# Mixture-of-experts layer with iterated local attention and grouped top-4 routing

A Trainium2 kernel in raw Bass, and a series of changes to it. Each change is traced through the code, then its result is given.

Five engine programs run side by side and are ordered by counted semaphores. `x_sb` holds 32 tiles of 128 tokens; attention updates tile 0, and a router picks four experts for each token. For each of tiles 1 to 31 the scalar engine writes four normalised copies into rows of `xg`, the vector engine adds pair numbers in column `D`, and the GPSIMD queue scatters the rows to `slots_dram` by indirect DMA. `PLAN` drives the tensor, scalar and vector engines through shared, dense and expert steps, with alternating PSUM banks and SBUF slots. Expert results are scattered to `pairs_dram`, loaded again and summed with their weights into `x_sb`, which is stored to `out`.

## The inputs

The reference program's inputs, by name, type and shape:

~~~text
L0_attn_x: float32 [8, 512, 256]
L0_attn_qw: float32 [256, 256]
L0_attn_qb: float32 [256]
L0_attn_kw: float32 [256, 256]
L0_attn_vw: float32 [256, 256]
L0_attn_vb: float32 [256]
L0_attn_ow: float32 [256, 256]
L0_attn_ob: float32 [256]
L0_attn_lna_w: float32 [256]
L0_attn_lnb_w: float32 [256]
L0_attn_lnc_w: float32 [16]
L0_attn_lnd_w: float32 [16]
L0_attn_lqw: float32 [16, 16]
L0_attn_lqb: float32 [16]
L0_attn_lkw: float32 [16, 16]
L0_attn_lkb: float32 [16]
L0_attn_lvw: float32 [16, 16]
L0_attn_lvb: float32 [16]
L0_ffn_router_weight: float32 [32, 256]
L0_ffn_router_bias: float32 [32]
L0_ffn_gate_w: float32 [32, 128, 256]
L0_ffn_up_w: float32 [32, 128, 256]
L0_ffn_down_w: float32 [32, 256, 128]
L0_ffn_shared_gate_w: float32 [256, 256]
L0_ffn_shared_up_w: float32 [256, 256]
L0_ffn_shared_down_w: float32 [256, 256]
~~~

## The kernel

This version passes the check below. Parts that the changes do not touch are left out, as marked.

~~~python
from contextlib import ExitStack
import numpy as np
import concourse.bass as bass
from concourse import mybir
F32 = mybir.dt.float32
BF16 = mybir.dt.bfloat16
I32 = mybir.dt.int32
U16 = mybir.dt.uint16
U32 = mybir.dt.uint32
ALU = mybir.AluOpType
ACT = mybir.ActivationFunctionType
AX = mybir.AxisListType
P = 128
BATCH, CTX, D = 8, 512, 256
HEADS, HD = 16, 16
ROWS = 16
TOKENS = BATCH * CTX
TT = TOKENS // P
REST = (CTX - ROWS) // ROWS
E, I, TOPK = 32, 128, 4
GROUPS, GSIZE, TOPG = 4, 8, 2
PAIRS = TOKENS * TOPK
KC = D // P
EPS = 1e-5
MASKED = -1e30
ITERATIONS = 3
DIFF_LIMIT, DIFF_FACTOR = 0.01, 0.1
ROUTE_SCALE = 2.5
SLOT_TILES = 156
assert (PAIRS - P * TOPK + E * (P - 1)) // P <= SLOT_TILES
GROUPS_OF_TILES = [(1, 9), (9, 17), (17, 25), (25, 32)]
POOL_GROUPS = [2, 3]
OUT_GROUPS = [(1, 9), (9, 17), (17, 25), (25, 28), (28, 30), (30, 32)]
LOADS = 8
N_MASKS = 20
N_CONSTS = 25
FIXED = 134
PART = 11
LATER = [(a, a + PART) for a in range(FIXED, SLOT_TILES, PART)]
assert LATER[-1][1] == SLOT_TILES
WEIGHT_PARTS = 2 * TOPK + 2
SHARED_FIRST = 4
PLAN = [("shared", t) for t in range(1, 1 + SHARED_FIRST)]
# ... lines 44 to 46 left out
LAST_DENSE = len(PLAN) - 1
PLAN += [("expert", u) for u in range(FIXED)]
STEPS = len(PLAN)
FIRST_EXPERT = STEPS - FIXED
def plan_step(s):
    return PLAN[s] if s < STEPS else ("expert", FIXED + s - STEPS)
def has_turn(s):
    kind, n = plan_step(s)
    return kind == "expert" or kind == "shared" and n > 0
TURNS = [0]
for _s in range(STEPS):
    TURNS.append(TURNS[-1] + has_turn(_s))
def turn_of(s):
    return TURNS[s] if s <= STEPS else TURNS[STEPS] + s - STEPS
STEP_OF_TURN = {turn_of(s): s for s in range(STEPS + SLOT_TILES - FIXED) if has_turn(s)}
def shared_count(t):
    return [n for kind, n in PLAN if kind == "shared"].index(t) + 1
MOVES = 3
RING = MOVES * TOPK
ROW = D + 1
BLANKS = 26
OUTS = 8
EIDS = 4
ATT_STEPS = 4 + 6 * ITERATIONS - 1 + 2
LOGIT_STEPS = [4 + 6 * it + 2 for it in range(ITERATIONS)]
TILES_AT = [0, 0, 8, 8, 8, 7] + [0] * (ATT_STEPS - 6)
ROUTED_AT = 5
assert sum(TILES_AT) == TT - 1 and TILES_AT[ROUTED_AT]
ROOTS = [1, 1, GROUPS_OF_TILES[0], GROUPS_OF_TILES[1], HEADS, GROUPS_OF_TILES[2], GROUPS_OF_TILES[3],
         *[HEADS] * ITERATIONS, 1]
ROW_PARTS = [("lna", D), ("lnb", D), ("ob", D), ("lqb", HD), ("lkb", HD), ("lvb", HD), ("lnc", HD),
             ("lnd", HD), ("bias", E)]
ROW_AT = {}
for _name, _n in ROW_PARTS:
    ROW_AT[_name] = (sum(n for _, n in ROW_PARTS[:len(ROW_AT)]), _n)
ROW_LEN = sum(n for _, n in ROW_PARTS)
def wait_if(eng, sem, count):
    if count > 0:
        eng.wait_ge(sem, count)
def used_parts(eng, slots, part):
    for a, b in LATER:
        with eng.If(slots > a * P):
            part(a, b)
def build_program(nc, x, qkvo, gate_up, down, sh_gate_up, sh_down, router, rows, cols, local, out,
                  tokens_dram, pairs_dram):
    ctx = ExitStack()
    with ctx:
        def sb(name, shape, dt=F32):
            return ctx.enter_context(nc.sbuf_tensor(name, shape, dt))
        def sem(name):
            return ctx.enter_context(nc.semaphore(name))
        two_banks = [ctx.enter_context(nc.psum_tensor(f"two_banks{i}", [P, 2, 512], F32)) for i in range(4)]
# ... lines 99 to 104 left out
        slots_dram = nc.dram_tensor("slots_dram", (SLOT_TILES * P, ROW), F32).ap()
# ... lines 106 to 125 left out
        def row(name):
            a, n = ROW_AT[name]
            return row_sb[:, a:a + n]
# ... lines 129 to 131 left out
        def piece(k, n=1):
            return scratch[:, k * TT * E:(k + n) * TT * E]
# ... lines 134 to 150 left out
        def lb(k, n=1):
            return loopb[:, k * D:(k + n) * D]
# ... lines 153 to 237 left out
        stored = sem("stored")
        turn_ps = [bank[0][:, 0:D].rearrange("p (c t) -> p c t", c=KC),
                   bank[1][:, 0:D].rearrange("p (c t) -> p c t", c=KC)]
        diff_ps = bank[1][:, D:D + 1]
        logit_ps = [bank[2], bank[3]]
        att_ps = bank[4:8]
        dense_ps = bank[7][:, 0:D]
        def y_ps(s):
            kind, n = plan_step(s)
            return bank[6 + n % 2 if kind == "expert" else 6][:, 0:D]
        gate_up_ps = [bank[2 + r].rearrange("p (m k i) -> p m k i", m=2, k=2) for r in range(2)]
        x_rest = x[:, ROWS:CTX, :].rearrange("b (q j) d -> q b (j d)", j=REST)
        out_rest = out[:, ROWS:CTX, :].rearrange("b (q j) d -> q b (j d)", j=REST)
# ... lines 251 to 255 left out
        def _(sp):
            sp.dma_start(x_sb[:, 0, :], x[:, 0:ROWS, :]).then_inc(att_x_in, 16)
            sp.dma_start(row_sb[:, :], rows.to_broadcast([P, ROW_LEN])).then_inc(small_in, 16)
            sp.dma_start(rt_w[:, :, :], router).then_inc(small_in, 16)
            for g, (a, b) in enumerate(GROUPS_OF_TILES):
                sp.dma_start(x_sb[:, a:b, :].rearrange("p j d -> p (j d)"),
                             x_rest[:, :, (a - 1) * D:(b - 1) * D]).then_inc(x_in[g], 16)
            sp.dma_start(sgu_w[:, :, :, :], sh_gate_up).then_inc(shared_w_in, 16)
            sp.dma_start(sdn_w[:, :, :], sh_down).then_inc(shared_w_in, 16)
            sp.wait_ge(blank_made, 2)
            for u in range(0, SLOT_TILES, BLANKS):
                sp.dma_start(slot_tiles[:, u:u + BLANKS, :],
                             blank[:, :].unsqueeze(1).to_broadcast([P, BLANKS, ROW])).then_inc(blanked, 16)
            for m in range(4):
                e = slice(8 * m, 8 * m + 8)
                sp.dma_start(gu_w[:, e], gate_up[:, e]).then_inc(expert_w_in, 16)
            sp.wait_ge(norm_ready, len(GROUPS_OF_TILES) + 1)
            for m in range(4):
                e = slice(8 * m, 8 * m + 8)
                sp.dma_start(dn_w[:, e], down[:, e]).then_inc(expert_w_in, 16)
            def load_tile(u):
                if u >= RING:
                    sp.wait_ge(x_turned, turn_of(FIRST_EXPERT + u - RING) + 1)
                    sp.wait_ge(scattered[(u - RING) % OUTS], 16 * ((u - RING) // OUTS + 1))
                sp.dma_start(xg[:, u % RING, 0:ROW], slot_tiles[:, u, :]).then_inc(xg_in[u % RING], 16)
            for r in range(RING):
                sp.wait_ge(moved[r], 16 * len(range(r, (TT - 1) * TOPK, RING)))
            sp.wait_ge(x_turned, turn_of(FIRST_EXPERT))
            for u in range(FIXED):
                load_tile(u)
                if u == RING:
                    sp.wait_ge(dense_added, 1)
                    sp.dma_start(out[:, 0:ROWS, :], x_sb[:, 0, :]).then_inc(stored, 16)
            for k in range(OUTS):
                sp.wait_ge(scattered[k], 16 * len(range(k, FIXED, OUTS)))
            def part(a, b):
                for u in range(a, b):
                    load_tile(u)
# ... lines 294 to 297 left out
            def store(a, b):
                sp.dma_start(out_rest[:, :, (a - 1) * D:(b - 1) * D],
                             x_sb[:, a:b, :].rearrange("p j d -> p (j d)")).then_inc(stored, 16)
            for n in range(TT - 1):
                if n >= LOADS:
# ... lines 303 to 308 left out
            for a, b in OUT_GROUPS:
                if b - 1 > TT - 1 - LOADS:
                    sp.wait_ge(tile_summed, b - 1)
                    store(a, b)
            sp.wait_ge(stored, 16 * (1 + len(OUT_GROUPS)))
        @block.gpsimd
        def _(pool):
            made = [0]
            def const(ins):
                made[0] += 1
                ins.then_inc(consts_made, 1)
                pool.wait_ge(consts_made, made[0])
# ... lines 321 to 325 left out
            def inverse_root(what):
                rstds[0] += 1
                pool.wait_ge(var_ready, rstds[0])
                if what == HEADS:
                    pool.tensor_tensor(hst[:, 3, :], hst[:, 2, :], half[:, 0:HEADS], ALU.pow).then_inc(rstd_ready, 1)
                else:
                    a, b = (0, 1) if what == 1 else what
                    pool.tensor_tensor(rstd[:, a:b], var_e[:, a:b], half[:, a:b], ALU.pow).then_inc(rstd_ready, 1)
            const(pool.memset(ones_f[:, :], 1.0))
            const(pool.memset(ones_b[:, :], 1.0))
# ... lines 336 to 360 left out
            const(pool.affine_select(lower[:, :], ones_b[:, :], [[1, P]], ALU.is_gt, 0.0, base=0,
                                     channel_multiplier=-1))
            assert made[0] == N_CONSTS
            for what in ROOTS[2:]:
                inverse_root(what)
                if what in GROUPS_OF_TILES[0:2]:
                    g = POOL_GROUPS[GROUPS_OF_TILES.index(what)]
                    a, b = GROUPS_OF_TILES[g]
                    pool.wait_ge(small_in, 32)
                    pool.wait_ge(x_in[g], 16)
                    pool.tensor_tensor(x_sb[:, a:b, :], x_sb[:, a:b, :],
                                       row("ob").unsqueeze(1).to_broadcast([P, b - a, D]),
                                       ALU.add).then_inc(bias_added, 1)
            pool.wait_ge(places_ready, 1)
            for k in range(TOPK // 2, TOPK):
                pool.tensor_tensor(work[:, k - 1, E:], hot_b[:, k, 1:].rearrange("p t e -> p (t e)"), sel[:, E:],
                                   ALU.mult).then_inc(places_hot, 1)
            pool.wait_ge(slots_ready, 1)
            pool.wait_ge(blanked, 16 * (SLOT_TILES // BLANKS))
            for n in range(TT - 1):
                pool.wait_ge(ids_set, n + 1)
                for k in range(TOPK):
                    r = n % MOVES * TOPK + k
                    pool.wait_ge(staged, n * TOPK + k + 1)
                    at = (n + 1) * TOPK + k
                    pool.indirect_dma_start(out=slots_dram,
                                            out_offset=bass.IndirectOffsetOnAxis(ap=slot_i[:, at:at + 1], axis=0),
                                            in_=xg[:, r, 0:ROW], in_offset=None).then_inc(moved[r], 16)
            def scatter(u):
                pool.wait_ge(y_ready, u + 1)
                pool.indirect_dma_start(out=pairs_dram,
                                        out_offset=bass.IndirectOffsetOnAxis(
                                            ap=xg[:, u % RING, D:ROW].bitcast(I32), axis=0),
                                        in_=yb[u % OUTS], in_offset=None, bounds_check=PAIRS - 1,
                                        oob_is_err=False).then_inc(scattered[u % OUTS], 16)
            for u in range(FIXED):
                scatter(u)
            pool.wait_ge(tables_ready, 1)
            slots = pool.value_load(used[0:1, 0:1], min_val=0, max_val=SLOT_TILES * P)
            def part(a, b):
                for u in range(a, b):
                    scatter(u)
                for k in range(OUTS):
                    pool.wait_ge(scattered[k], 16 * len(range(k, b, OUTS)))
            used_parts(pool, slots, part)
            pool.sem_inc(parts_scattered, 1)
        @block.scalar
        def _(act):
# ... lines 409 to 411 left out
            def normalise(n, t):
                if n >= 4:
                    act.wait_ge(xn_turned, n - 3)
                act.activation(xn[:, n % 4, :], x_sb[:, t, :], ACT.Identity, bias=shift[:, t:t + 1],
                               scale=rstd[:, t:t + 1]).then_inc(xn_ready, 1)
            def keep_turned(n):
                act.wait_ge(xn_turned, n + 1)
                if n >= 2:
                    act.wait_ge(logits_done, n - 1)
                act.activation(xnT[:, n % 2], turn_ps[n % 2], ACT.Copy).then_inc(xnT_ready, 1)
            def scores(a, b):
                for h in range(2):
                    lo, hi = max(a, 16 * h), min(b, 16 * h + 16)
                    if lo < hi:
                        act.activation(sc3[:, lo:hi, :], logit_ps[h][:, (lo - 16 * h) * E:(hi - 16 * h) * E]
                                       .rearrange("p (t e) -> p t e", e=E), ACT.Sigmoid).then_inc(scores_done, 1)
            def load_table(function):
                act.activation(table_out[:, :], half[:, 0:1], function)
            act.wait_ge(consts_made, 1)
            n = exps = 0
            for step, tiles in enumerate(TILES_AT):
                for _ in range(tiles):
                    t = tile_order[n]
                    for g, (a, b) in enumerate(GROUPS_OF_TILES):
                        if t == a:
                            act.wait_ge(norm_ready, g + 1)
# ... lines 438 to 446 left out
                if step in LOGIT_STEPS:
                    act.wait_ge(att_exp, 2 * exps + 1)
                    act.activation(prob, prob, ACT.Exp, scale=float(HD) ** -0.5).then_inc(att_exp, 1)
                    exps += 1
                if step + 1 in LOGIT_STEPS:
                    act.wait_ge(att_pe, step + 1)
                    act.activation(at_T[:, :, :].rearrange("p c t -> p (c t)"), att_ps[1][:, 0:D], ACT.Copy
                                   ).then_inc(att_ready, 1)
                if step - 1 in LOGIT_STEPS:
                    act.wait_ge(att_pe, step + 1)
                    act.activation(probT[:, :, :].rearrange("p j t -> p (j t)"), att_ps[3][:, :], ACT.Copy
                                   ).then_inc(att_ready, 1)
            load_table(ACT.Sigmoid)
            act.wait_ge(norm_ready, len(GROUPS_OF_TILES) + 1)
            normalise(n, 0)
            keep_turned(n)
            act.wait_ge(logits_done, TT)
            scores(0, 1)
            def stage(n):
                t = n + 1
                if n >= MOVES:
                    act.wait_ge(x_turned, turn_of(PLAN.index(("shared", t - MOVES))) + 1)
                for k in range(TOPK):
                    r = n % MOVES * TOPK + k
                    if n >= MOVES:
                        act.wait_ge(moved[r], 16 * (n // MOVES))
                    act.activation(xg[:, r, 0:D], x_sb[:, t, :], ACT.Identity, bias=shift[:, t:t + 1],
                                   scale=rstd[:, t:t + 1]).then_inc(staged, 1)
            act.wait_ge(slots_ready, 1)
            for n in range(MOVES - 1):
                stage(n)
            load_table(ACT.Silu)
            def keep_x(s):
                if has_turn(s):
                    j = turn_of(s)
                    act.wait_ge(x_turned, j + 1)
                    if j >= 2:
                        act.wait_ge(gu_done, STEP_OF_TURN[j - 2] + 1)
                    act.activation(xT[:, j % 2], turn_ps[j % 2], ACT.Copy).then_inc(xT_ready, 1)
            def gate(s):
                act.wait_ge(gu_done, s + 1)
                wait_if(act, hid_ready, s - 1)
                if plan_step(s)[0] == "shared":
                    ins = act.activation(silu[:, s % 2].rearrange("p (m i) -> p m i", m=2), gate_up_ps[s % 2][:, :, 0, :],
                                         ACT.Silu)
                else:
                    ins = act.activation(silu[:, s % 2, 0:I], bank[2 + s % 2][:, 0:I], ACT.Silu)
                ins.then_inc(silu_done, 1)
            def keep_y(s):
                kind, u = plan_step(s)
                if kind == "expert":
                    act.wait_ge(y_done, s + 1)
                    wait_if(act, scattered[u % OUTS], 16 * (u // OUTS))
                    act.activation(yb[u % OUTS], y_ps(s), ACT.Copy).then_inc(y_ready, 1)
            def steps_of(a, end):
                keep_x(a)
                keep_x(a + 1)
                for s in range(a, end):
                    gate(s)
                    kind, t = plan_step(s)
                    if kind == "shared" and 0 < t <= TT - MOVES:
                        stage(t - 1 + MOVES - 1)
                    if s + 2 < end:
                        keep_x(s + 2)
                    if s > a + 1:
                        keep_y(s - 2)
                for s in range(end - 2, end):
                    keep_y(s)
            def part(a, b):
                steps_of(FIRST_EXPERT + a, FIRST_EXPERT + b)
            steps_of(0, STEPS)
            act.wait_ge(tables_ready, 1)
            slots = act.value_load(used[0:1, 0:1], min_val=0, max_val=SLOT_TILES * P)
            used_parts(act, slots, part)
        @block.tensor
        def _(pe):
            pe.wait_ge(consts_made, 3)
            pe.wait_ge(small_in, 32)
            def turn(n):
                pe.wait_ge(xn_ready, n + 1)
                if n >= 2:
                    pe.wait_ge(xnT_ready, n - 1)
                for c in range(KC):
                    ins = pe.transpose(turn_ps[n % 2][:, c, :], xn[:, n % 4, c * P:(c + 1) * P], ident[:, :])
                ins.then_inc(xn_turned, 1)
            def logits(n, t):
                pe.wait_ge(xnT_ready, n + 1)
                o = logit_ps[t // 16][:, (t % 16) * E:(t % 16 + 1) * E]
                for c in range(KC):
                    ins = pe.matmul(o, xnT[:, n % 2, c, :], rt_w[:, c, :], start=(c == 0), stop=(c == KC - 1),
                                    skip_group_check=True)
                ins.then_inc(logits_done, 1)
            step, turned = [0], [0]
            def after_dve():
                for _ in range(TILES_AT[step[0]]):
                    n = turned[0]
                    turn(n)
                    if n:
                        logits(n - 1, tile_order[n - 1])
                    turned[0] += 1
                if step[0] == ROUTED_AT:
                    logits(TT - 2, tile_order[TT - 2])
                step[0] += 1
                pe.wait_ge(att_ready, step[0])
            after_dve()
            pe.wait_ge(attw_in, 48)
            for m, src in enumerate((at_a, at_b)):
                for c in range(KC):
                    ins = pe.transpose(att_ps[0][:, (m * KC + c) * P:(m * KC + c + 1) * P],
# ... lines 556 to 624 left out
            def pairs_before(a, b):
                for k in range(TOPK):
                    ins = pe.matmul(bank[4 + a // 16][:, (a % 16) * E:((b - 1) % 16 + 1) * E], lower[:, :],
                                    hot_b[:, k, a:b, :].rearrange("p t e -> p (t e)"),
                                    start=(k == 0), stop=(k == TOPK - 1), skip_group_check=True)
                return ins
            def pairs_of(a, b):
                at = (a + 1) % TT
                for h in range(2):
                    o = bank[6 + h].rearrange("p (e t) -> p e t", t=TT)[:, :, at:at + b - a]
                    for k in range(TOPK):
                        ins = pe.matmul(o, ones_b[:, :], hot_b[:, k, a:b, 16 * h:16 * h + 16].rearrange("p t e -> p e t"),
                                        start=(k == 0), stop=(k == TOPK - 1), skip_group_check=True)
                return ins
            pe.wait_ge(hot_ready, 1)
            pairs_of(1, TT - 1)
            pairs_of(TT - 1, TT).then_inc(counts_done, 1)
            turn(TT - 1)
            pairs_before(1, 16)
            pairs_before(16, TT).then_inc(counts_done, 1)
            logits(TT - 1, 0)
            pe.wait_ge(ecol_ready, 1)
            for c in range(2):
                ins = pe.matmul(bank[0][0:1, c * P:(c + 1) * P], ecol[:, c:c + 1], ident[:, :], start=True,
                                stop=True)
            ins.then_inc(eid_turned, 1)
            pe.wait_ge(tables_ready, 1)
            pe.wait_ge(shared_w_in, 32)
            def turn_x(s):
                kind, n = plan_step(s)
                if has_turn(s):
                    j = turn_of(s)
                    if kind == "shared":
                        src = xg[:, (n - 1) % MOVES * TOPK, 0:D]
                        pe.wait_ge(staged, (n - 1) * TOPK + 1)
                    else:
                        src = xg[:, n % RING, 0:D]
                        pe.wait_ge(xg_in[n % RING], 16 * (n // RING + 1))
                    wait_if(pe, xT_ready, j - 1)
                    for c in range(KC):
                        ins = pe.transpose(turn_ps[j % 2][:, c, :], src[:, c * P:(c + 1) * P], ident[:, :])
                    ins.then_inc(x_turned, 1)
            def gate_up_of(s, eid):
                kind, n = plan_step(s)
                if has_turn(s):
                    j = turn_of(s)
                    pe.wait_ge(xT_ready, j + 1)
                    rows = xT[:, j % 2]
                else:
                    rows = xnT[:, (TT - 1) % 2]
                if (kind, n) == ("dense", 0):
                    pe.wait_ge(expert_w_in, 128)
                wait_if(pe, hid_ready, s - 1)
                for c in range(KC):
                    if kind == "shared":
                        w, o = sgu_w[:, :, c, :], bank[2 + s % 2].rearrange("p (m n) -> p m n", m=2)
                    elif kind == "dense":
                        w, o = gu_w[:, n, c, :], bank[2 + s % 2][:, 0:2 * I]
                    else:
                        w = gu_w[:, bass.ds(eid, 1), c, :].rearrange("p a i -> p (a i)")
                        o = bank[2 + s % 2][:, 0:2 * I]
                    ins = pe.matmul(o, rows[:, c, :], w, start=(c == 0), stop=(c == KC - 1))
                ins.then_inc(gu_done, 1)
            def turn_hid(s):
                pe.wait_ge(hid_ready, s + 1)
                wait_if(pe, hidT_ready, s - 1)
                for m in range(2 if plan_step(s)[0] == "shared" else 1):
                    ins = pe.transpose(bank[4 + s % 2][:, m * P:(m + 1) * P], hid[:, s % 2, m * P:(m + 1) * P],
                                       ident[:, :])
                ins.then_inc(hid_turned, 1)
            def y_bank_free(s):
                kind, n = plan_step(s)
                if kind == "shared":
                    wait_if(pe, shared_added, shared_count(n) - 1)
                elif n == 0:
                    pe.wait_ge(dense_added, 1)
                    pe.wait_ge(shared_added, TT)
                elif n >= 2:
                    pe.wait_ge(y_ready, n - 1)
            def down_of(s, eid):
                kind, n = plan_step(s)
                pe.wait_ge(hidT_ready, s + 1)
                o = y_ps(s)
                if kind == "dense":
                    ins = pe.matmul(dense_ps, hidT[:, s % 2, 0:P], dn_w[:, n, :], start=(n == 0), stop=(n == E - 1),
                                    skip_group_check=True)
                elif kind == "shared":
                    y_bank_free(s)
                    for m in range(2):
# ... lines 714 to 720 left out
            def steps_of(a, end):
                ids = {}
                def load_ids(s):
                    kind, u = plan_step(s)
                    first = u // EIDS * EIDS
                    if kind == "expert" and first not in ids:
                        _, ids[first] = nc.values_load_multi_w_load_instructions(
                            eids[0:1, first:first + EIDS], engines=(mybir.EngineType.PE,), min_val=0, max_val=E - 1,
                            skip_runtime_bounds_check_because="clamped to E - 1 where the table is made")
                def eid(s):
                    kind, u = plan_step(s)
                    return ids[u // EIDS * EIDS][u % EIDS] if kind == "expert" else None
                load_ids(a)
                turn_x(a)
                load_ids(a + 1)
                turn_x(a + 1)
                for s in range(a, end):
                    gate_up_of(s, eid(s))
                    if s > a:
                        turn_hid(s - 1)
                    if s > a + 1:
                        down_of(s - 2, eid(s - 2))
                    if s + 2 < end:
                        load_ids(s + 2)
                        turn_x(s + 2)
                turn_hid(end - 1)
                down_of(end - 2, eid(end - 2))
                down_of(end - 1, eid(end - 1))
            def part(a, b):
                steps_of(FIRST_EXPERT + a, FIRST_EXPERT + b)
# ... lines 751 to 754 left out
        def _(dve):
            done = [0]
            def seq(ins):
                done[0] += 1
                ins.then_inc(dve_seq, 1)
                dve.wait_ge(dve_seq, done[0])
            roots = [0]
            def root():
                roots[0] += 1
                dve.wait_ge(rstd_ready, roots[0])
            def ask_root(a, b):
                dve.tensor_scalar(var_e[:, a:b], mv[:, a:b, 1:2].rearrange("p t a -> p (t a)"), EPS, None, ALU.add
                                  ).then_inc(var_ready, 1)
            def shifts(a, b):
                root()
                dve.scalar_tensor_tensor(shift[:, a:b], mv[:, a:b, 0:1].rearrange("p t a -> p (t a)"), -1.0,
                                         rstd[:, a:b], ALU.mult, ALU.mult).then_inc(norm_ready, 1)
            def statistics(g):
                a, b = GROUPS_OF_TILES[g]
# ... lines 774 to 776 left out
                else:
                    seq(dve.tensor_tensor(x_sb[:, a:b, :], x_sb[:, a:b, :],
                                          row("ob").unsqueeze(1).to_broadcast([P, b - a, D]), ALU.add))
                for t in range(a, b):
                    ins = dve.bn_stats(stats[:, t, :], x_sb[:, t, :])
                seq(ins)
                for t in range(a, b):
# ... lines 784 to 786 left out
            def route(a, b):
                n = b - a
                TG = n * GROUPS
# ... lines 790 to 792 left out
                sel3 = sel_ab.rearrange("p (t e) -> p t e", e=E)
                seq(dve.tensor_tensor(sel3, sc3[:, a:b, :], row("bias").unsqueeze(1).to_broadcast([P, n, E]), ALU.add))
                yield
                s8 = sel_ab.rearrange("p (n j) -> p n j", j=GSIZE)
# ... lines 797 to 800 left out
                yield
                for level, width in enumerate((2, 1)):
                    h_new, h_min, l_max, l_new = [work[:, 1 + level, k * TG:(k + width) * TG].rearrange(
                        "p (n j) -> p n j", j=width) for k in range(0, 4 * width, width)]
# ... lines 805 to 811 left out
                def groups(k):
                    return small[:, k, 0:TG].rearrange("p (t g) -> p t g", g=GROUPS)
# ... lines 814 to 851 left out
            def fill(parts):
                for _ in range(parts):
                    next(others, None)
            pes, exps = [0], [0]
            def to_pe(ins):
                ins.then_inc(att_ready, 1)
            def from_pe():
                pes[0] += 1
                dve.wait_ge(att_pe, pes[0])
            def by_scalar():
                pes[0] += 1
            dve.wait_ge(att_x_in, 16)
            x0 = x_sb[:, 0, :]
            def centred(dst, src):
                seq(dve.bn_stats(stats[:, 0, :], src))
                seq(dve.bn_aggr(mv[:, 0, :], stats[:, 0, :]))
                ask_root(0, 1)
                root()
                seq(dve.tensor_scalar(dst, src, mv[:, 0, 0:1], rstd[:, 0:1], ALU.subtract, ALU.mult))
# ... lines 871 to 903 left out
            def heads(ap):
                return ap.rearrange("p (h d) -> p h d", d=HD)
            def per_head(ap):
                return ap.unsqueeze(2).to_broadcast([P, HEADS, HD])
            def per_dim(ap):
                return ap.unsqueeze(1).to_broadcast([P, HEADS, HD])
            def ask_head_roots():
                seq(dve.tensor_tensor(at_d, at_c, at_c, ALU.mult))
                seq(dve.tensor_reduce(hst[:, 0, :], heads(at_d), AX.X, ALU.add))
                dve.tensor_scalar(hst[:, 2, :], hst[:, 0, :], 1.0 / HD, EPS, ALU.mult, ALU.add).then_inc(var_ready, 1)
            def head_norm(dst, ps, bias, weight, fill_wait):
                seq(dve.tensor_tensor(heads(at_c), heads(ps), per_dim(row(bias)), ALU.add))
                ask_head_roots()
                fill_wait()
                root()
                seq(dve.tensor_tensor(heads(at_c), heads(at_c), per_head(hst[:, 3, :]), ALU.mult))
                return dve.tensor_tensor(heads(dst), heads(at_c), per_dim(row(weight)), ALU.mult)
# ... lines 921 to 936 left out
            def per_row(ap):
                return ap.unsqueeze(2).to_broadcast([P, HEADS, 32])
            def difference():
                seq(dve.tensor_tensor(at_b, att_out[:, 1, :], att_out[:, 0, :], ALU.subtract))
                dve.tensor_reduce(dsum[:, 0:1], at_b, AX.X, ALU.add, apply_absolute_value=True
                                  ).then_inc(diff_ready, 1)
            def decide():
                dve.wait_ge(diff_summed, 1)
                seq(dve.tensor_scalar(dsum[:, 1:2], diff_ps, 1.0 / (TOKENS * D), None, ALU.mult))
                seq(dve.tensor_scalar(dsum[:, 2:3], dsum[:, 1:2], DIFF_FACTOR, DIFF_LIMIT, ALU.mult, ALU.add))
                seq(dve.tensor_tensor(dsum[:, 3:4], dsum[:, 1:2], dsum[:, 2:3], ALU.is_lt))
                seq(dve.tensor_copy(stop_i[:, :], dsum[:, 3:4]))
            for it in range(ITERATIONS):
# ... lines 950 to 961 left out
                seq(dve.tensor_tensor(prob3, prob3,
                                      batch_mask[:, :, :].rearrange("p a k -> p (a k)").unsqueeze(1).to_broadcast([P, HEADS, 32]),
                                      ALU.add))
                seq(dve.tensor_reduce(hst[:, 0, :], prob3, AX.X, ALU.max))
# ... lines 966 to 985 left out
                else:
                    seq(ins)
            to_pe(dve.copy_predicated(att_out[:, 2, :], stop_i[:, 0:1].to_broadcast([P, D]), att_out[:, 1, :]))
            fill(1)
            from_pe()
# ... lines 991 to 1036 left out
            def set_ids(n):
                r = n % MOVES * TOPK
                if n >= MOVES:
                    for k in range(TOPK):
                        dve.wait_ge(moved[r + k], 16 * (n // MOVES))
                ids = xg[:, r:r + TOPK, D:ROW].rearrange("p r a -> p (r a)").bitcast(I32)
                dve.tensor_scalar(ids, pair_0[:, :], float((n + 1) * TOPK), None, ALU.add).then_inc(ids_set, 1)
            for n in range(MOVES - 1):
                set_ids(n)
            dve.tensor_copy(used[0:1, 0:1], ends[0:1, E - 1:E])
            for c in range(2):
                ins = dve.tensor_tensor(e_row[:, 6 + c, :], ends, iota_p[:, c:c + 1].to_broadcast([P, E]),
                                        ALU.is_le)
            seq(ins)
# ... lines 1051 to 1053 left out
            dve.wait_ge(eid_turned, 1)
            dve.tensor_copy(eids[0:1, :], bank[0][0:1, 0:2 * P]).then_inc(tables_ready, 1)
            for _ in route(0, 1):
                pass
# ... lines 1058 to 1066 left out
            def weights(part):
                k, reduce = divmod(part, 2)
                if k < TOPK and not reduce:
                    seq(dve.tensor_tensor(hot_score, hot_b[:, k], sc3, ALU.mult))
                elif k < TOPK:
# ... lines 1072 to 1075 left out
                else:
                    seq(dve.reciprocal(sum4, sum4))
                    seq(dve.tensor_scalar(sum4, sum4, ROUTE_SCALE, None, ALU.mult))
                    seq(dve.tensor_tensor(wts[:, :, :], wts[:, :, :],
                                          sum4.unsqueeze(2).to_broadcast([P, TT, TOPK]), ALU.mult))
            def hidden(s):
                kind, n = plan_step(s)
                dve.wait_ge(silu_done, s + 1)
                wait_if(dve, hid_turned, s - 1)
                up = bank[2 + s % 2][:, I:2 * I]
                if kind == "shared":
                    ins = dve.tensor_tensor(hid[:, s % 2].rearrange("p (m i) -> p m i", m=2),
                                            silu[:, s % 2].rearrange("p (m i) -> p m i", m=2),
                                            gate_up_ps[s % 2][:, :, 1, :], ALU.mult)
                elif kind == "dense":
                    ins = dve.scalar_tensor_tensor(hid[:, s % 2, 0:I], silu[:, s % 2, 0:I], w0[:, n:n + 1], up, ALU.mult,
                                                   ALU.mult)
                else:
                    ins = dve.tensor_tensor(hid[:, s % 2, 0:I], silu[:, s % 2, 0:I], up, ALU.mult)
                ins.then_inc(hid_ready, 1)
            def keep_hid(s):
                n = 2 * P if plan_step(s)[0] == "shared" else P
                dve.wait_ge(hid_turned, s + 1)
                wait_if(dve, y_done, s - 1)
                dve.tensor_copy(hidT[:, s % 2, 0:n], bank[4 + s % 2][:, 0:n]).then_inc(hidT_ready, 1)
            def add_to_x(s):
                kind, t = plan_step(s)
                if kind == "shared":
                    dve.wait_ge(y_done, s + 1)
                    dve.tensor_tensor(x_sb[:, t, :], y_ps(s), x_sb[:, t, :], ALU.add
                                      ).then_inc(shared_added, 1)
                elif s == LAST_DENSE:
                    dve.wait_ge(y_done, s + 1)
                    dve.wait_ge(shared_added, shared_count(0))
                    dve.tensor_tensor(x_sb[:, 0, :], dense_ps, x_sb[:, 0, :], ALU.add).then_inc(dense_added, 1)
            def steps_of(a, end):
                for s in range(a, end):
                    hidden(s)
                    if s > a:
                        keep_hid(s - 1)
                    if s > a + 1:
                        add_to_x(s - 2)
                    if 1 <= s <= WEIGHT_PARTS:
                        weights(s - 1)
                    kind, t = plan_step(s)
                    if kind == "shared" and 0 < t <= TT - MOVES:
                        set_ids(t - 1 + MOVES - 1)
                keep_hid(end - 1)
            def part(a, b):
                steps_of(FIRST_EXPERT + a, FIRST_EXPERT + b)
            steps_of(0, STEPS)
            slots = dve.value_load(used[0:1, 0:1], min_val=0, max_val=SLOT_TILES * P)
            used_parts(dve, slots, part)
            for n in range(0, TT - 1, 2):
                here = [m for m in (n, n + 1) if m < TT - 1]
                for k in range(TOPK):
                    for i, m in enumerate(here):
                        if k == 0:
                            dve.wait_ge(pairs_in[m % LOADS], 16 * (m // LOADS + 1))
                        else:
                            dve.wait_ge(added, n * (TOPK - 1) + (k - 1) * len(here) + i + 1)
                        ins = dve.scalar_tensor_tensor(x_sb[:, m + 1, :], load4[:, m % LOADS, k, :],
                                                       wts[:, m + 1, k:k + 1], x_sb[:, m + 1, :], ALU.mult, ALU.add)
                        if k < TOPK - 1:
                            ins.then_inc(added, 1)
                        else:
                            ins.then_inc(tile_summed, 1)
def kernel(**inputs):
    import concourse.bacc as bacc
    from concourse.bass_utils import run_bass_kernel_spmd
    a = {n.replace("L0_attn_", "").replace("L0_ffn_", ""): np.asarray(v) for n, v in inputs.items()}
    def chunked(w):
        w = w.reshape(*w.shape[:-2], -1, P, w.shape[-1])
        return np.ascontiguousarray(np.moveaxis(w, -2, 0))
    gate_up = np.concatenate([a["gate_w"], a["up_w"]], axis=1).transpose(0, 2, 1)
    shared = np.concatenate([a["shared_gate_w"].reshape(2, I, D), a["shared_up_w"].reshape(2, I, D)],
                            axis=1).transpose(0, 2, 1)
    wide = {"lna": "lna_w", "lnb": "lnb_w", "lnc": "lnc_w", "lnd": "lnd_w", "bias": "router_bias"}
    arrays = {
        "in_x": np.ascontiguousarray(a["x"]),
        "in_qkvo": chunked(np.stack([a[n].T for n in ("qw", "kw", "vw", "ow")])),
        "in_gate_up": chunked(gate_up),
        "in_down": np.ascontiguousarray(a["down_w"].transpose(2, 0, 1)),
        "in_sh_gate_up": chunked(shared),
        "in_sh_down": chunked(a["shared_down_w"].T),
        "in_router": chunked(a["router_weight"].T),
        "in_rows": np.concatenate([a[wide.get(n, n)] for n, _ in ROW_PARTS])[None],
        "in_cols": np.ascontiguousarray(np.concatenate([a["qb"].reshape(KC, P), a["vb"].reshape(KC, P)]).T),
        "in_local": np.ascontiguousarray(
            np.stack([np.tile(a[n].T, (P // HD, 1)) for n in ("lqw", "lkw", "lvw")], axis=1)),
    }
    nc = bacc.Bacc("TRN2", target_bir_lowering=False, num_devices=1)
    args = [nc.dram_tensor(n, v.shape, mybir.dt.from_np(v.dtype), kind="ExternalInput").ap()
            for n, v in arrays.items()]
    out = nc.dram_tensor("out", (BATCH, CTX, D), F32, kind="ExternalOutput").ap()
    tokens_dram = nc.dram_tensor("tokens_dram", (TOKENS, D), F32).ap()
    pairs_dram = nc.dram_tensor("pairs_dram", (PAIRS, D), F32).ap()
    build_program(nc, *args, out, tokens_dram, pairs_dram)
    r = run_bass_kernel_spmd(nc, [arrays], core_ids=[0])
    return r.results[0]["out"]
~~~

## The check

Each version is built for the chip and then run in the instruction-level simulator with its race detector on. The run must end, and the outputs must be finite and agree with the reference within bounds. A version can fail by a data race (a PSUM bank conflict among them), a semaphore race, a deadlock, NaN or inf, wrong values, a read of memory that it has not written, or a refusal by the build. The simulator fills memory that was never written with NaN and refuses most reads of bytes that still belong to an earlier tile.

## Change 1, to the kernel above

~~~diff
--- before.py
+++ after.py
@@ -510,6 +510,9 @@
                         keep_x(s + 2)
                     if s > a + 1:
                         keep_y(s - 2)
+                    kind, t = plan_step(s)
+                    if kind == "shared" and 0 < t <= TT - MOVES:
+                        stage(t - 1 + MOVES - 1)
                 for s in range(end - 2, end):
                     keep_y(s)
             def part(a, b):
@@ -1126,18 +1129,20 @@
             steps_of(0, STEPS)
             slots = dve.value_load(used[0:1, 0:1], min_val=0, max_val=SLOT_TILES * P)
             used_parts(dve, slots, part)
+            sums = 0
             for n in range(0, TT - 1, 2):
                 here = [m for m in (n, n + 1) if m < TT - 1]
                 for k in range(TOPK):
-                    for i, m in enumerate(here):
+                    for m in here:
                         if k == 0:
                             dve.wait_ge(pairs_in[m % LOADS], 16 * (m // LOADS + 1))
                         else:
-                            dve.wait_ge(added, n * (TOPK - 1) + (k - 1) * len(here) + i + 1)
+                            dve.wait_ge(added, sums - len(here) + 1)
                         ins = dve.scalar_tensor_tensor(x_sb[:, m + 1, :], load4[:, m % LOADS, k, :],
                                                        wts[:, m + 1, k:k + 1], x_sb[:, m + 1, :], ALU.mult, ALU.add)
                         if k < TOPK - 1:
                             ins.then_inc(added, 1)
+                            sums += 1
                         else:
                             ins.then_inc(tile_summed, 1)
 def kernel(**inputs):
~~~

The change adds a `stage` call after `keep_y` in the scalar engine's `steps_of`, and derives the final loop's `added` threshold from a running count, `sums`. Two things are to be checked: whether each tile is staged into `xg` exactly once, with `staged` matching its waiters' counts, and whether every wait on `added`, including those at `k == TOPK - 1`, covers the previous sum into the same `x_sb` tile.

`PLAN[0]` is `("shared", 1)`, so at s = 0 `0 < t <= TT - MOVES` holds and `stage(t - 1 + MOVES - 1)` is `stage(2)`. The scalar engine now calls it twice, after `gate(s)` and again after `keep_x(s + 2)`. Two earlier calls leave `staged` at 8 and the first `stage(2)` brings it to 12. The scatter loop's `n * TOPK + k + 1` = 9 is then met, and its indirect DMA reads `xg[:, r, 0:ROW]` at r = 8. The second `stage(2)` rewrites row 8. Since n = 2 is below `MOVES` = 3, it skips the wait on `moved[r]`; `keep_x(2)` waits only on counts of the tensor engine, among them its read of row 8. Write and DMA read are unordered, a data race, and `staged` gains eight for this tile.

For k = 1 and 2, `sums - len(here) + 1` yields each tile's own previous count. At k = 3 `sums` stops growing, so both tiles of a pair wait for 3n + 5, while the second tile's previous sum is increment 3n + 6. This second fault stands after `steps_of(0, STEPS)`, so the row 8 race is met first.

Verdict: it fails with a data race.

Result: the version failed with a data race.

~~~text
RaceCondition: Single-core race (core 0)
WRITE(loopb) without proper synchronization with prior op READ(loopb) that updates moved8 to 16, but this WRITE only waited on moved8 >= 0. The prior op is SDMA packets on SWDGE queue 0 (qPoolDynamic) engines 0,1,2,3,4,5,6,7,8,9,10,11,12,13,14,15 (#8 on engine 0).
Prior Instruction I-771 :  PL DMACopy out=[dt.float32@slots_dram_set:[[257, 19968], [1, 257]]] in=[dt.float32@loopb_set+2080:[[5632, 128], [1, 257]], dt.int32@slot_i_set+12:[[128, 128], [1, 1]], R[Pool_last_index_769]] queue=qPoolDynamic mode=Copy oob_is_err=True cce_op=AluOpType.bypass single_packet=False ant_dge_precooked=False  update:S[moved8]+=16
[cut]
~~~

## Change 2, to the kernel above

~~~diff
--- before.py
+++ after.py
@@ -379,9 +379,9 @@
             pool.wait_ge(blanked, 16 * (SLOT_TILES // BLANKS))
             for n in range(TT - 1):
                 pool.wait_ge(ids_set, n + 1)
+                pool.wait_ge(staged, n + 1)
                 for k in range(TOPK):
                     r = n % MOVES * TOPK + k
-                    pool.wait_ge(staged, n * TOPK + k + 1)
                     at = (n + 1) * TOPK + k
                     pool.indirect_dma_start(out=slots_dram,
                                             out_offset=bass.IndirectOffsetOnAxis(ap=slot_i[:, at:at + 1], axis=0),
@@ -466,12 +466,12 @@
                 t = n + 1
                 if n >= MOVES:
                     act.wait_ge(x_turned, turn_of(PLAN.index(("shared", t - MOVES))) + 1)
-                for k in range(TOPK):
-                    r = n % MOVES * TOPK + k
-                    if n >= MOVES:
-                        act.wait_ge(moved[r], 16 * (n // MOVES))
-                    act.activation(xg[:, r, 0:D], x_sb[:, t, :], ACT.Identity, bias=shift[:, t:t + 1],
-                                   scale=rstd[:, t:t + 1]).then_inc(staged, 1)
+                r = n % MOVES * TOPK
+                if n >= MOVES:
+                    for k in range(TOPK):
+                        act.wait_ge(moved[r + k], 16 * (n // MOVES))
+                act.activation(xg[:, r:r + TOPK, 0:D], x_sb[:, t, :].unsqueeze(1).to_broadcast([P, TOPK, D]),
+                               ACT.Identity, bias=shift[:, t:t + 1], scale=rstd[:, t:t + 1]).then_inc(staged, 1)
             act.wait_ge(slots_ready, 1)
             for n in range(MOVES - 1):
                 stage(n)
@@ -656,7 +656,7 @@
                     j = turn_of(s)
                     if kind == "shared":
                         src = xg[:, (n - 1) % MOVES * TOPK, 0:D]
-                        pe.wait_ge(staged, (n - 1) * TOPK + 1)
+                        pe.wait_ge(staged, n)
                     else:
                         src = xg[:, n % RING, 0:D]
                         pe.wait_ge(xg_in[n % RING], 16 * (n // RING + 1))
~~~

The change replaces the `TOPK` activations per tile in `stage` with one broadcast activation that increments `staged` once, and rescales the waits on `staged`. Two things are to be checked: whether the counts awaited by the scatter loop and `turn_x` imply that the tile's `xg` copies are complete, and whether the `moved` and `x_turned` waits free all `TOPK` rows before the single write.

Each `stage` call now issues one activation that writes `xg[:, r:r + TOPK, 0:D]` and adds 1 to `staged` when it completes. `stage(0)` and `stage(1)` run before the loop, and t = 1 to 29 give `stage(2)` to `stage(30)`: 31 increments. Tile index n is increment n + 1, so the scatter loop's `staged, n + 1` stands for all four rows, up to 31 at n = 30. `turn_x` counts tiles from 1 and reads the rows of index n - 1, so its `staged, n` is the same increment. Both readers find complete copies.

Rows r to r + 3 have five earlier readers: four indirect DMAs and the tensor engine's turn of tile t - 3. For n >= 3 every `moved[r + k]` must reach `16 * (n // MOVES)`, one 16 for each earlier use of that row, before the activation is issued. The `x_turned` wait covers the turn. The DMAs of index n - 3 need `staged` at only n - 2, which precedes this call, so no circle forms. `set_ids` writes column `D`, outside `0:D`, so the wide write disturbs no id.

Verdict: it passes the check.

Result: the version passed the check.

## Change 3, to the kernel above

~~~diff
--- before.py
+++ after.py
@@ -379,9 +379,9 @@
             pool.wait_ge(blanked, 16 * (SLOT_TILES // BLANKS))
             for n in range(TT - 1):
                 pool.wait_ge(ids_set, n + 1)
+                pool.wait_ge(staged, n + 1)
                 for k in range(TOPK):
                     r = n % MOVES * TOPK + k
-                    pool.wait_ge(staged, n * TOPK + k + 1)
                     at = (n + 1) * TOPK + k
                     pool.indirect_dma_start(out=slots_dram,
                                             out_offset=bass.IndirectOffsetOnAxis(ap=slot_i[:, at:at + 1], axis=0),
~~~

The change replaces the scatter loop's per-copy wait on `staged` with one wait per tile, for `n + 1`, ahead of the `TOPK` indirect DMAs. Two things are to be checked: whether `staged` reaching `n + 1` implies that all `TOPK` copies of tile `n` are in `xg`, and whether the increments `stage` makes on `staged` agree with the counts awaited by the scatter loop and `turn_x`.

`stage` issues `TOPK` = 4 activations for each tile, and each one carries `.then_inc(staged, 1)`. For n = 0 the copies into rows 0, 1, 2 and 3 of `xg` are increments 1, 2, 3 and 4. The scatter loop now waits once for `staged` to reach n + 1 = 1, which proves row 0 only. It then issues four indirect DMAs without another wait on the scalar engine. The DMA for k = 1 reads `xg[:, 1, 0:ROW]`, whose activation is increment 2. The other wait, on `ids_set`, covers only the vector engine's ids in column `D`. The read of row 1 is unordered against the scalar engine's write of it, which is a data race, and on a chip the DMA could carry old bytes to `slots_dram`.

The counts part further as n grows. Tile index n is complete at 4n + 4, while the loop asks for n + 1, so at n = 1 the wait for 2 is met by the second copy of tile index 0. `turn_x` still waits for `(n - 1) * TOPK + 1`, which matches four increments per tile and covers the first row, the one that it reads. Only the scatter loop disagrees with `stage`, and its first uncovered read is row 1.

Verdict: it fails with a data race.

Result: the version failed with a data race.

~~~text
RaceCondition: Single-core race (core 0)
READ(loopb) without proper synchronization with prior op WRITE(loopb) which is Activation instruction #83, but this READ is only synchronized with Activation instructions through #82. The current op is SDMA packets on SWDGE queue 0 (qPoolDynamic) engines 0,1,2,3,4,5,6,7,8,9,10,11,12,13,14,15 (#1 on engine 0).
Prior Instruction I-2018 : ACT Activation out=[dt.float32@loopb_set+260:[[5632, 128], [1, 256]]] in=[dt.float32@x_sb_set+256:[[8192, 128], [1, 256]], dt.float32@shift_set+1:[[32, 128], [1, 1]], dt.float32@rstd_set+1:[[32, 128], [1, 1]], 0] func=ActivationFunctionType.Identity  update:S[staged]++1
[cut]
~~~
